# A change to a kernel

A Trainium2 kernel in Tile for eight cores. Each change is traced through the code before it is run; then its result is given, and at the end why.

## The inputs

From the reference program:

~~~python
kernel_name = 'mk_decoder_postln_d1_seqx_r4_56c701'
~~~

The reference program's inputs, by name, type and shape, before any split over the cores:

~~~text
x: bfloat16 [1, 2048, 256]
ctx_1024: bfloat16 [1, 1601, 256]
L0_attn_Wq: bfloat16 [64, 256]
L0_attn_Wk: bfloat16 [64, 256]
L0_attn_Wv: bfloat16 [64, 256]
L0_attn_Wo: bfloat16 [256, 64]
L0_xattn_Wq: bfloat16 [256, 1024]
L0_xattn_Wkv: bfloat16 [256, 2048]
L0_xattn_Wout: bfloat16 [1024, 256]
L0_xattn_bout: bfloat16 [256]
L0_ffn_w1_w: bfloat16 [1024, 256]
L0_ffn_w1_s: bfloat16 [1024]
L0_ffn_w2_w: bfloat16 [1024, 256]
L0_ffn_w2_s: bfloat16 [1024]
L0_ffn_h1_w: bfloat16 [1024, 1024]
L0_ffn_h1_s: bfloat16 [1024]
L0_ffn_h2_w: bfloat16 [1024, 1024]
L0_ffn_h2_s: bfloat16 [1024]
L0_ffn_w3_w: bfloat16 [256, 1024]
L0_ffn_w3_s: bfloat16 [256]
~~~

## The kernel

This version passes the check below.

~~~python
import numpy as np
import concourse.bass as bass
import concourse.tile as tile
from concourse import mybir
from concourse.expressions import smin
BF = mybir.dt.bfloat16
F32 = mybir.dt.float32
AF = mybir.ActivationFunctionType
OP = mybir.AluOpType
ET = mybir.EngineType
AX = ("core_a", "core_b", "hbm")
NCTX = 1601
D = 256
H = 1024
ROWS = 256
def _bf16(v):
    b = (int(np.float32(v).view(np.uint32)) + 0x8000) & 0xFFFF0000
    return float(np.uint32(b).view(np.float32))
EDEN = (_bf16(1e-6), _bf16(1e-6 - _bf16(1e-6)))
def input_shard_spec():
    return {"x": (None, AX, None), "L0_xattn_Wkv": (AX, None)}
def _table():
    t = np.zeros((8, 16), np.float32)
    for r in range(8):
        t[r, 0:8] = np.arange(8) < r
        t[r, 8] = -float(256 * r - min(256 * r, NCTX - 256))
        t[r, 9] = float(NCTX - 256 * r)
    return t
def kernel(tc, ins, outs):
    nc = tc.nc
    out = outs[0]
    x, ctx = ins["x"], ins["ctx_1024"]
    wq, wk, wv, wo = (ins["L0_attn_W" + c] for c in "qkvo")
    xwkv, xwout, xbout = ins["L0_xattn_Wkv"], ins["L0_xattn_Wout"], ins["L0_xattn_bout"]
    w1, w2, h1, h2, w3 = (ins["L0_ffn_%s_w" % n] for n in ("w1", "w2", "h1", "h2", "w3"))
    s1, s2, sh1, sh2, s3 = (ins["L0_ffn_%s_s" % n] for n in ("w1", "w2", "h1", "h2", "w3"))
    dep_sync = mybir.DependencyInfo(mybir.DependencyClass.Sync, mybir.DependencyReason.DATA)
    table = nc.inline_tensor(_table(), name="rank_table")
    with (
        tc.sbuf_pool(name="sb", bufs=1) as sb,
        tc.psum_pool(name="ps", bufs=1) as pp,
        tc.manual_schedule(engines={ET.PE, ET.Activation, ET.DVE, ET.Pool, ET.SP}),
    ):
        def bank(i, name, dt=F32):
            return pp.tile([128, 512 if dt == F32 else 1024], dt, name=name, tag="b%d" % i, bufs=1)
        def T(shape, dt, name, **kw):
            return sb.tile(shape, dt, name=name, **kw)
        def transpose(dst, src, n=128):
            nc.tensor.transpose(dst, src, ident[:, 0:n])
        dif = T([128, 2, ROWS], F32, "dif")
        nc.gpsimd.iota(dif[:], pattern=[[-128, 2], [1, ROWS]], base=0, channel_multiplier=-1,
                       allow_small_or_imprecise_dtypes=True)
        xo = T([128, 2, D], BF, "xo")
        nc.sync.dma_start(out=xo[:], in_=x[0].rearrange("(j p) d -> p j d", p=128))
        wn = T([128, 3, D], BF, "wn")
        for i, w in enumerate((wk, wv, wq)):
            nc.sync.dma_start(out=wn[0:64, i, :], in_=w[:, :])
        xwv = T([32, H], BF, "xwv")
        nc.gpsimd.dma_start(out=xwv[:], in_=xwkv[:, H : 2 * H])
        xwo = T([128, 8, D], BF, "xwo")
        def load_xwo(eng, a, b):
            eng.dma_start(out=xwo[:, a:b, :], in_=xwout[a * 128 : b * 128, :].rearrange("(b p) d -> p b d", p=128))
        load_xwo(nc.gpsimd, 0, 2)
        load_xwo(nc.gpsimd, 2, 4)
        load_xwo(nc.sync, 4, 8)
        won = T([128, 2, 128], BF, "won")
        nc.sync.dma_start(out=won[:, :, 0:64], in_=wo[:, :].rearrange("(j p) k -> p j k", p=128))
        win = [T([128, 8, D], BF, "win%d" % i) for i in range(2)]
        def load_win(i, a, b):
            return nc.sync.dma_start(out=win[i][:, a:b, :], in_=(w1, w2)[i][a * 128 : b * 128, :].rearrange(
                "(b p) d -> p b d", p=128))
        load_win(0, 0, 2)
        zt = T([128, 512], BF, "zt")
        nc.vector.memset(zt[:], 0.0)
        eps = T([128, 1], F32, "eps")
        nc.vector.memset(eps[:], 1e-5)
        junk = T([128, 1], F32, "junk")
        nc.scalar.activation(junk[:], eps[:], AF.Exp)
        pid = nc.scalar.partition_id()
        tab = T([128, 16], F32, "tab")
        nc.scalar.dma_start(out=tab[:], in_=table[bass.ds(pid, 1), :].to_broadcast([128, 16]))
        ctxa = T([128, 2, D], BF, "ctxa")
        nc.scalar.dma_start(out=ctxa[:], in_=ctx[0, bass.ds(smin(pid * 256, NCTX - 256), 256), :].rearrange(
            "(j p) d -> p j d", p=128))
        nc.vector.memset(wn[64:128], 0.0)
        ident = T([128, 128], BF, "ident")
        nc.vector.tensor_scalar(ident[:], dif[:, 0, 0:128], 0.0, None, op0=OP.is_equal)
        kf = T([128, 2, 128], BF, "kf")
        nc.vector.memset(kf[:, :, 64:128], 0.0)
        vo = T([128, 2, 65], BF, "vo")
        nc.vector.memset(vo[:, :, 64:65], 1.0)
        c128 = T([128, 128], BF, "c128")
        nc.vector.memset(c128[:], 1.0 / 128)
        ones = T([128, 128], BF, "ones")
        nc.vector.memset(ones[:], 1.0)
        nc.vector.memset(won[:, :, 64:128], 0.0)
        xwvT = T([128, 384], BF, "xwvT")
        nc.vector.memset(xwvT[:, 256:384], 0.0)
        qT = T([128, ROWS], BF, "qT")
        nc.vector.memset(qT[64:128, :], 0.0)
        imask = T([128, 8, 128], BF, "imask")
        nc.vector.memset(imask[:], 0.0)
        ex = T([128, 8, 66], BF, "ex")
        nc.vector.memset(ex[64:128, :, :], 0.0)
        bo = T([128, D], BF, "bo")
        nc.vector.memset(bo[:], 0.0)
        scn = T([128, 128], BF, "scn")
        nc.vector.memset(scn[:], 0.0)
        woT = T([65, D + 1], BF, "woT")
        eden = T([128, D + 1], BF, "eden")
        tri = T([128, 128], BF, "tri")
        mhalf = T([128, 1], F32, "mhalf")
        nc.gpsimd.memset(mhalf[:], -0.5)
        nc.sync.dma_start(out=bo[0:1, :], in_=xbout[None, :])
        exc = T([128, 8, 2], BF, "exc")
        M = T([128, 2, D], BF, "M")
        every = [T([128, 8, D], BF, "every%d" % j) for j in range(2)]
        pw = bank(7, "pw")
        def warm(n, cols=128):
            for _ in range(n):
                nc.tensor.matmul(pw[:, 0:cols], zt[:, 0:128], zt[:, 0:cols], start=True, stop=True)
        with tc.collective(
            replica_groups=[list(range(8))], shared_outs=[ex[:], exc[:], M[:]], sems=3
        ) as cc:
            warm(4, 512)
            warm(1)
            xoT = T([128, 2, ROWS], BF, "xoT")
            wT = T([128, 3, 2, 64], BF, "wT")
            px_ = [bank(k, "px_%d" % k, BF) for k in range(2)]
            pwT = [bank(2 + i, "pwT%d" % i, BF) for i in range(3)]
            def wtrans(i):
                for k in range(2):
                    transpose(pwT[i][:, k * 64 : k * 64 + 64], wn[:, i, k * 128 : k * 128 + 128], 64)
                nc.scalar.copy(wT[:, i].rearrange("p k c -> p (k c)"), pwT[i][:, 0:128])
            for k in range(2):
                for j in range(2):
                    transpose(px_[k][:, j * 128 : j * 128 + 128], xo[:, j, k * 128 : k * 128 + 128])
                nc.vector.tensor_copy(xoT[:, k, :], px_[k][:, 0:256])
            wtrans(0)
            warm(2, 176)
            wtrans(1)
            pk, pv = bank(5, "pk"), bank(6, "pv")
            for j in range(2):
                o = pk[:, j * 64 : j * 64 + 64]
                nc.tensor.matmul(o, c128[:], ones[:, 0:64], start=True, stop=False)
                for k in range(2):
                    nc.tensor.matmul(o, xoT[:, k, j * 128 : j * 128 + 128], wT[:, 0, k, :],
                                     start=False, stop=(k == 1))
            warm(1, 160)
            ke = T([128, 128], F32, "ke")
            nc.scalar.activation(ke[:], pk[:, 0:128], AF.Exp, bias=-1.0)
            for j in range(2):
                for k in range(2):
                    nc.tensor.matmul(pv[:, j * 64 : j * 64 + 64], xoT[:, k, j * 128 : j * 128 + 128],
                                     wT[:, 1, k, :], start=(k == 0), stop=(k == 1))
            nc.vector.memset(eden[:], 0.0)
            nc.vector.memset(eden[0:2, D : D + 1], EDEN[1])
            nc.vector.memset(eden[0:1, D : D + 1], EDEN[0])
            nc.vector.memset(woT[:], 0.0)
            nc.vector.memset(woT[64:65, D : D + 1], 1.0)
            nc.vector.tensor_scalar(tri[:], dif[:, 0, 0:128], 0.0, None, op0=OP.is_ge)
            nc.scalar.copy(vo[:, :, 0:64], pv[:, 0:128].rearrange("p (j c) -> p j c", j=2))
            nc.vector.scalar_tensor_tensor(kf[:, :, 0:64], ke[:].rearrange("p (j c) -> p j c", j=2), 1.0,
                                           pk[:, 0:128].rearrange("p (j c) -> p j c", j=2),
                                           op0=OP.min, op1=OP.max)
            wtrans(2)
            pxw = bank(3, "pxw", BF)
            for ib in range(8):
                nc.tensor.transpose(pxw[:, ib * 32 : ib * 32 + 32], xwv[:, ib * 128 : ib * 128 + 128],
                                    ident[0:32, 0:32])
            nc.scalar.copy(xwvT[:, 0:256], pxw[:, 0:256])
            pS = bank(2, "pS")
            for j in range(2):
                nc.tensor.matmul(pS[:, 0:65], kf[:, j, :], vo[:, j, :], start=(j == 0), stop=(j == 1))
            rm = T([128, 2], BF, "rm")
            nc.vector.tensor_scalar(rm[:], dif[:, :, 0], tab[:, 8:9], None, op0=OP.is_le)
            pay = T([64, 66], BF, "pay")
            nc.gpsimd.memset(pay[:], 0.0)
            paid = nc.vector.tensor_copy(pay[:, 0:65], pS[0:64, 0:65])
            sel = T([128, 2, ROWS], BF, "sel")
            nc.vector.tensor_scalar(sel[:], dif[:], tab[:, 8:9], None, op0=OP.is_equal)
            nc.gpsimd.tensor_tensor(imask[:, :, 0:64], ident[:, 0:64].unsqueeze(1).to_broadcast([128, 8, 64]),
                                    tab[:, 0:8].unsqueeze(2).to_broadcast([128, 8, 64]), op=OP.mult)
            cc.remote_dma_broadcast_einops(ex[0:64], pay[:], remote_sem=cc.sems[0], repeat="R p f -> S p R f")
            cc.wait_inc(cc.sems[0], 16, acquire=[ex[:]])
            def behind(load, inst):
                tc.add_manual_dep(load.ins, inst.ins.name, dep_sync, reason="the send goes first")
            behind(load_win(1, 0, 4), paid)
            load_win(0, 2, 4)
            for i, w in enumerate((s1, s2, sh1, sh2)):
                nc.sync.dma_start(out=scn[8 * i : 8 * i + 8, :], in_=w.rearrange("(b p) -> b p", p=128))
            pq = [bank(j, "pq%d" % j) for j in range(2)]
            qe = [T([64, 128], F32, "qe%d" % j) for j in range(2)]
            for j in range(2):
                o = pq[j][0:64, 0:128]
                nc.tensor.matmul(o, c128[:, 0:64], ones[:], start=True, stop=False)
                for k in range(2):
                    nc.tensor.matmul(o, wT[:, 2, k, :], xoT[:, k, j * 128 : j * 128 + 128],
                                     start=False, stop=(k == 1))
                nc.scalar.activation(qe[j][:], pq[j][0:64, 0:128], AF.Exp, bias=-1.0)
            nc.scalar.activation(junk[:], eps[:], AF.Sqrt)
            pkT = bank(4, "pkT", BF)
            for j in range(2):
                transpose(pkT[:, j * 128 : j * 128 + 128], kf[:, j, :])
            kT = T([128, ROWS], BF, "kT")
            for j in range(2):
                nc.vector.scalar_tensor_tensor(qT[0:64, j * 128 : j * 128 + 128], qe[j][:], 1.0,
                                               pq[j][0:64, 0:128], op0=OP.min, op1=OP.max)
            nc.vector.tensor_copy(kT[:], pkT[:, 0:256])
            cperm = ctxa[:].rearrange("p j (c b) -> p j b c", b=2)
            pc = bank(1, "pc")
            ctxT = T([128, 2, 2, ROWS], BF, "ctxT")
            def pc_mm(b):
                for j in range(2):
                    nc.tensor.matmul(pc[:, b * 256 : b * 256 + 256], cperm[:, j, b], sel[:, j, :],
                                     start=(j == 0), stop=(j == 1))
            psum_c = bank(6, "psum_c")
            for b in range(2):
                for j in range(2):
                    nc.tensor.matmul(psum_c[:, b : b + 1], cperm[:, j, b], rm[:, j : j + 1],
                                     start=(j == 0), stop=(j == 1))
            payc = T([128, 2], BF, "payc")
            nc.vector.tensor_copy(payc[:], psum_c[:, 0:2])
            cc.remote_dma_broadcast_einops(exc[:], payc[:], remote_sem=cc.sems[1], repeat="R p f -> S p R f")
            cc.wait_inc(cc.sems[1], 16, acquire=[exc[:]])
            pM = bank(3, "pM")
            for n, ib in enumerate((0, 1, 2, 3, 4, 5, 6, 7)):
                nc.tensor.matmul(pM[:, 0:256], xwvT[:, ib * 32 : ib * 32 + 128], xwo[:, ib, :],
                                 start=(n == 0), stop=(n == 7))
            mine = T([32, D], BF, "mine")
            mined = nc.scalar.copy(mine[:], pM[0:32, 0:256])
            thr = T([128, 1], F32, "thr")
            nc.vector.tensor_tensor(thr[:], tab[:, 9:10], dif[:, 0, 0:1], op=OP.add)
            late = T([128, ROWS], BF, "late")
            nc.vector.tensor_scalar(late[:], dif[:, 0, :], thr[:], None, op0=OP.is_ge)
            pwo = bank(2, "pwo", BF)
            for j in range(2):
                transpose(pwo[:, j * 128 : j * 128 + 128], won[:, j, :])
            nc.vector.tensor_copy(woT[0:64, 0:D], pwo[0:64, 0:D])
            pa0, pa1 = bank(5, "pa0"), bank(0, "pa1")
            aT = T([128, 3, 128], BF, "aT")
            nc.tensor.matmul(pa0[:, 0:128], kT[:, 0:128], qT[:, 0:128], start=True, stop=True)
            nc.tensor.matmul(pa1[:, 0:128], kT[:, 0:128], qT[:, 128:256], start=True, stop=True)
            nc.tensor.matmul(pa1[:, 128:256], kT[:, 128:256], qT[:, 128:256], start=True, stop=True)
            nc.vector.tensor_tensor(aT[:, 0, :], pa0[:, 0:128], tri[:], op=OP.mult)
            pP = bank(4, "pP")
            for r in range(8):
                nc.tensor.matmul(pP[:, 0:65], imask[:, r, :], ex[:, r, 0:65], start=(r == 0), stop=(r == 7))
            S = T([128, 65], BF, "S")
            nc.vector.tensor_copy(S[:], pP[:, 0:65])
            nc.vector.tensor_copy(aT[:, 1, :], pa1[:, 0:128])
            nc.vector.tensor_tensor(aT[:, 2, :], pa1[:, 128:256], tri[:], op=OP.mult)
            pc_mm(0)
            pc_mm(1)
            nc.scalar.copy(ctxT[:, 0], pc[:, 0:512].rearrange("p (b s) -> p b s", b=2))
            banks_w = {(0, 0): 2, (1, 0): 1, (0, 1): 6, (1, 1): 5, (0, 2): 2, (1, 2): 1, (0, 3): 6, (1, 3): 5}
            w1T = T([128, 2, H], BF, "w1T")
            w2T = T([128, 2, H], BF, "w2T")
            def glu_weights(i, q, out_dve=False):
                p = bank(banks_w[i, q], "pww", BF)
                for k in range(2):
                    for o in range(2):
                        transpose(p[:, k * 256 + o * 128 : k * 256 + o * 128 + 128],
                                  win[i][:, 2 * q + o, k * 128 : k * 128 + 128])
                args = (w1T, w2T)[i][:, :, q * 256 : q * 256 + 256], p[:, 0:512].rearrange("p (k o) -> p k o", k=2)
                if out_dve:
                    return lambda: nc.vector.tensor_copy(*args)
                nc.scalar.copy(*args)
            glu_weights(0, 0)
            pn = [bank((6, 5)[j], "pn%d" % j) for j in range(2)]
            po = [bank((4, 0)[j], "po%d" % j) for j in range(2)]
            def eden_mm(j):
                nc.tensor.matmul(po[j][:, 0 : D + 1], ones[:], eden[:], start=True, stop=False)
            nc.tensor.matmul(pn[0][0:65, 0:128], S[:], qT[:, 0:128], start=True, stop=False)
            nc.tensor.matmul(pn[0][0:65, 0:128], vo[:, 0, :], aT[:, 0, :], start=False, stop=True)
            eden_mm(0)
            nc.tensor.matmul(pn[1][0:65, 0:128], S[:], qT[:, 128:256], start=True, stop=False)
            for t in range(2):
                nc.tensor.matmul(pn[1][0:65, 0:128], vo[:, t, :], aT[:, 1 + t, :], start=False, stop=(t == 1))
            meanT = T([128, 2], F32, "meanT")
            nT = [T([65, 128], BF, "nT%d" % j) for j in range(2)]
            eden_mm(1)
            for j in range(2):
                nc.vector.tensor_copy(nT[j][:], pn[j][0:65, 0:128])
                if j == 0:
                    nc.vector.tensor_reduce(meanT[:], exc[:].rearrange("p r c -> p c r"),
                                            axis=mybir.AxisListType.X, op=OP.add)
                nc.tensor.matmul(po[j][:, 0 : D + 1], nT[j][:], woT[:], start=False, stop=True)
            cc.remote_dma_broadcast_einops(M[:], mine[:], remote_sem=cc.sems[2],
                                           repeat="R (q b) d -> S (R q) b d", sizes={"b": 2})
            cc.wait_inc(cc.sems[2], 16, acquire=[M[:]])
        behind(load_win(0, 4, 8), mined)
        load_win(1, 4, 8)
        s3b = T([128, D], BF, "s3b")
        nc.sync.dma_start(out=s3b[:], in_=s3[None, :].to_broadcast([128, D]))
        h1T = T([128, 8, H], BF, "h1T")
        h2T = T([128, 8, H], BF, "h2T")
        w3T = T([128, 8, D], BF, "w3T")
        for w, wT_, a, b in ((h1, h1T, 0, 256), (h1, h1T, 256, 512), (h1, h1T, 512, 1024),
                             (h2, h2T, 0, 512), (h2, h2T, 512, 1024)):
            nc.sync.dma_start_transpose(out=wT_[:, :, a:b], in_=w[a:b, :])
        nc.sync.dma_start_transpose(out=w3T[:], in_=w3[:, :])
        def mean_rows():
            for b in range(2):
                nc.gpsimd.tensor_scalar(ctxT[:, 1, b, :], late[:], meanT[:, b : b + 1], 1.0 / NCTX,
                                        op0=OP.mult, op1=OP.mult)
        x1 = [T([128, D], F32, "x1_%d" % j) for j in range(2)]
        z = [T([128, D], BF, "z%d" % j) for j in range(2)]
        x2 = T([128, 2, D], BF, "x2")
        x2T = T([128, 2, ROWS], BF, "x2T")
        e1, rs = ([T([128, 1], F32, "%s%d" % (n, j)) for j in range(2)] for n in ("e1", "rs"))
        mv, st = {}, {}
        def bn_st(src, tag):
            st[tag] = T([128, 6], F32, tag + "st")
            nc.vector.bn_stats(st[tag][:], src)
        def bn_ag(tag):
            mv[tag] = T([128, 2], F32, tag + "mv")
            nc.vector.bn_aggr(mv[tag][:], st[tag][:])
            return mv[tag][:, 1:2]
        def bn(src, tag, between=None):
            bn_st(src, tag)
            if between:
                between()
            return bn_ag(tag)
        def rsqrt_pool(dst, var, add):
            nc.vector.tensor_scalar(dst[:], var, add, None, op0=OP.add)
            nc.gpsimd.tensor_tensor(dst[:], dst[:], mhalf[:], op=OP.pow)
        def x1_(j):
            nc.vector.scalar_tensor_tensor(x1[j][:], xo[:, j, :], po[j][:, D : D + 1], po[j][:, 0:D],
                                           op0=OP.mult, op1=OP.add)
        def e1_(j):
            nc.scalar.activation(e1[j][:], po[j][:, D : D + 1], AF.Square, scale=float(np.sqrt(1e-5)))
        def z_(j):
            nc.vector.scalar_tensor_tensor(z[j][:], x1[j][:], rs[j][:], px[j][:, 0:256], op0=OP.mult, op1=OP.add)
        def x2_(j):
            nc.vector.tensor_scalar(x2[:, j, :], z[j][:], mv["b%d" % j][:, 0:1], rs[j][:],
                                    op0=OP.subtract, op1=OP.mult)
        def x2T_(j, b, act):
            js = slice(j * 128, j * 128 + 128)
            pt = bank(b, "pt%d" % j, BF)
            for k in range(2):
                transpose(pt[:, k * 128 : k * 128 + 128], x2[:, j, k * 128 : k * 128 + 128])
            (nc.scalar.copy if act else nc.vector.tensor_copy)(x2T[:, :, js], pt[:, 0:256].rearrange("p (k s) -> p k s", k=2))
        px = [bank(3, "px0"), bank(4, "px1")]
        def px_mm(j, h):
            if h == 0:
                nc.tensor.matmul(px[j][:, 0:256], ones[:], bo[:], start=True, stop=False)
            for b in range(2):
                nc.tensor.matmul(px[j][:, 0:256], ctxT[:, h, b, j * 128 : j * 128 + 128], M[:, b, :],
                                 start=False, stop=(h == 1 and b == 1))
        mean_rows()
        x1_(0)
        e1_(0)
        va = bn(x1[0][:], "a0")
        glu_weights(1, 0)
        glu_weights(0, 1)
        px_mm(0, 0)
        nc.scalar.activation(rs[0][:], va, AF.Sqrt, bias=e1[0][:])
        glu_weights(1, 1)
        px_mm(0, 1)
        x1_(1)
        e1_(1)
        glu_weights(0, 2)
        px_mm(1, 0)
        px_mm(1, 1)
        nc.vector.reciprocal(rs[0][:], rs[0][:])
        bn_st(x1[1][:], "a1")
        z_(0)
        nc.scalar.activation(rs[1][:], bn_ag("a1"), AF.Sqrt, bias=e1[1][:])
        glu_weights(1, 2)
        bn_st(z[0][:], "b0")
        nc.vector.reciprocal(rs[1][:], rs[1][:])
        nc.scalar.activation(rs[0][:], bn_ag("b0"), AF.Sqrt, bias=eps[:])
        nc.scalar.activation(junk[:], eps[:], AF.Silu)
        z_(1)
        psc = bank(0, "psc", BF)
        transpose(psc[:, 0:32], scn[:], 32)
        sc = T([128, 32], F32, "sc")
        out03 = glu_weights(0, 3, True)
        out13 = glu_weights(1, 3, True)
        nc.vector.reciprocal(rs[0][:], rs[0][:])
        x2_(0)
        nc.vector.tensor_copy(sc[:], psc[:, 0:32])
        bn_st(z[1][:], "b1")
        warm(10, 256)
        x2T_(0, 0, False)
        rsqrt_pool(rs[1], bn_ag("b1"), 1e-5)
        out03()
        out13()
        order = [3, 0, 2, 1, 4, 6, 5, 7]
        def nb():
            order.append(order.pop(0))
            return order[-1]
        ha = T([128, 8, ROWS], BF, "ha")
        hb = T([128, 8, ROWS], BF, "hb")
        hc = T([128, 8, ROWS], BF, "hc")
        def glu(os, s):
            n = s.stop - s.start
            for o in os:
                pg = bank(nb(), "pg")
                for i, wT_ in enumerate((w1T, w2T)):
                    for k in range(2):
                        nc.tensor.matmul(pg[:, i * n : i * n + n], wT_[:, k, o * 128 : o * 128 + 128],
                                         x2T[:, k, s], start=(k == 0), stop=(k == 1))
                sg = T([128, 256], F32, "sg", tag="sg", bufs=8)
                nc.scalar.activation(sg[:, 0:n], pg[:, 0:n], AF.Silu, scale=sc[:, o : o + 1])
                nc.vector.scalar_tensor_tensor(ha[:, o, s], pg[:, n : 2 * n], sc[:, 8 + o : 9 + o], sg[:, 0:n],
                                               op0=OP.mult, op1=OP.mult)
        def hidden_mm(ph, wT_, src, o, s):
            for k in range(8):
                nc.tensor.matmul(ph, wT_[:, k, o * 128 : o * 128 + 128], src[:, k, s], start=(k == 0), stop=(k == 7))
        def hidden_out(ph, dst, so, o, s):
            nc.scalar.activation(dst[:, o, s], ph, AF.Gelu, scale=sc[:, so + o : so + o + 1])
        def hidden(wT_, src, dst, so, os, s):
            for o in os:
                ph = bank(nb(), "ph")[:, 0 : s.stop - s.start]
                hidden_mm(ph, wT_, src, o, s)
                hidden_out(ph, dst, so, o, s)
        def last(cc, j):
            py = bank(nb(), "py")[:, 0:256]
            nc.tensor.matmul(py, ident[:], x2[:, j, :], start=True, stop=False)
            for k in range(8):
                nc.tensor.matmul(py, hc[:, k, j * 128 : j * 128 + 128], w3T[:, k, :], start=False, stop=(k == 7))
            r3 = T([128, 1], F32, "r3%d" % j)
            rsqrt_pool(r3, bn(py, "c%d" % j), 1e-5)
            y = T([128, D], BF, "y%d" % j)
            nc.vector.tensor_scalar(y[:], py, mv["c%d" % j][:, 0:1], r3[:], op0=OP.subtract, op1=OP.mult)
            cc.remote_dma_broadcast_einops(every[j][:], y[:], remote_sem=cc.sems[j],
                                           repeat="R p f -> S p R f")
            cc.wait_inc(cc.sems[j], 16, acquire=[every[j][:]])
            nc.sync.dma_start(out=out[0].rearrange("(r j p) d -> j p r d", r=8, p=128)[j], in_=every[j][:])
        half = [slice(0, 128), slice(128, 256)]
        glu(range(3), half[0])
        x2_(1)
        glu(range(3, 6), half[0])
        x2T_(1, 7, False)
        glu(range(6, 8), half[0])
        glu(range(8), half[1])
        hidden(h1T, ha, hb, 16, range(8), half[0])
        hidden(h1T, ha, hb, 16, range(8), half[1])
        nc.vector.tensor_tensor(w3T[:], w3T[:], s3b[:].unsqueeze(1).to_broadcast([128, 8, D]), op=OP.mult)
        with tc.collective(
            replica_groups=[list(range(8))], shared_outs=[every[0][:], every[1][:]], sems=2
        ) as cc:
            hidden(h2T, hb, hc, 24, range(8), half[0])
            last(cc, 0)
            hidden(h2T, hb, hc, 24, range(8), half[1])
            last(cc, 1)
~~~

## The check

Each version is built for the chip and then run in the instruction-level simulator with its race detector on. The run must end, and the outputs must be finite and agree with the reference within bounds. A version can fail by a data race, a semaphore race, a deadlock, NaN or inf, wrong values, a read of memory that it has not written, or a refusal by the build. The simulator fills memory that was never written with NaN and refuses most reads of bytes that still belong to an earlier tile. Tile gives a tile its slot at its first write; tiles of one tag take their slots in the order in which the code first writes them, while other ready work may be reordered; a deadlock over slots is found when the kernel is built.

## Change 1, to the kernel above

~~~diff
--- before.py
+++ after.py
@@ -353,56 +353,60 @@
         e1_(0)
         va = bn(x1[0][:], "a0")
         glu_weights(1, 0)
+        nc.scalar.activation(rs[0][:], va, AF.Sqrt, bias=e1[0][:])
         glu_weights(0, 1)
         px_mm(0, 0)
-        nc.scalar.activation(rs[0][:], va, AF.Sqrt, bias=e1[0][:])
-        glu_weights(1, 1)
         px_mm(0, 1)
         x1_(1)
         e1_(1)
-        glu_weights(0, 2)
+        glu_weights(1, 1)
         px_mm(1, 0)
         px_mm(1, 1)
+        glu_weights(0, 2)
         nc.vector.reciprocal(rs[0][:], rs[0][:])
+        z_(0)
         bn_st(x1[1][:], "a1")
-        z_(0)
+        bn_st(z[0][:], "b0")
         nc.scalar.activation(rs[1][:], bn_ag("a1"), AF.Sqrt, bias=e1[1][:])
+        nc.scalar.activation(rs[0][:], bn_ag("b0"), AF.Sqrt, bias=eps[:])
         glu_weights(1, 2)
-        bn_st(z[0][:], "b0")
-        nc.vector.reciprocal(rs[1][:], rs[1][:])
-        nc.scalar.activation(rs[0][:], bn_ag("b0"), AF.Sqrt, bias=eps[:])
-        nc.scalar.activation(junk[:], eps[:], AF.Silu)
-        z_(1)
         psc = bank(0, "psc", BF)
         transpose(psc[:, 0:32], scn[:], 32)
         sc = T([128, 32], F32, "sc")
-        out03 = glu_weights(0, 3, True)
+        glu_weights(0, 3)
         out13 = glu_weights(1, 3, True)
+        nc.vector.reciprocal(rs[1][:], rs[1][:])
+        z_(1)
         nc.vector.reciprocal(rs[0][:], rs[0][:])
         x2_(0)
+        bn_st(z[1][:], "b1")
+        warm(8, 256)
+        nc.scalar.activation(rs[1][:], bn_ag("b1"), AF.Sqrt, bias=eps[:])
+        nc.scalar.activation(junk[:], eps[:], AF.Silu)
+        x2T_(0, 0, False)
         nc.vector.tensor_copy(sc[:], psc[:, 0:32])
-        bn_st(z[1][:], "b1")
-        warm(10, 256)
-        x2T_(0, 0, False)
-        rsqrt_pool(rs[1], bn_ag("b1"), 1e-5)
-        out03()
         out13()
-        order = [3, 0, 2, 1, 4, 6, 5, 7]
+        nc.vector.reciprocal(rs[1][:], rs[1][:])
+        x2_(1)
+        order = [3, 4, 2, 1, 6, 5, 0, 7]
         def nb():
             order.append(order.pop(0))
             return order[-1]
+        pair = [None]
         ha = T([128, 8, ROWS], BF, "ha")
         hb = T([128, 8, ROWS], BF, "hb")
         hc = T([128, 8, ROWS], BF, "hc")
         def glu(os, s):
             n = s.stop - s.start
             for o in os:
-                pg = bank(nb(), "pg")
+                if o % 2 == 0:
+                    pair[0] = bank(nb(), "pg")
+                pg = pair[0][:, o % 2 * 2 * n : (o % 2 + 1) * 2 * n]
                 for i, wT_ in enumerate((w1T, w2T)):
                     for k in range(2):
                         nc.tensor.matmul(pg[:, i * n : i * n + n], wT_[:, k, o * 128 : o * 128 + 128],
                                          x2T[:, k, s], start=(k == 0), stop=(k == 1))
-                sg = T([128, 256], F32, "sg", tag="sg", bufs=8)
+                sg = T([128, 128], F32, "sg", tag="sg", bufs=8)
                 nc.scalar.activation(sg[:, 0:n], pg[:, 0:n], AF.Silu, scale=sc[:, o : o + 1])
                 nc.vector.scalar_tensor_tensor(ha[:, o, s], pg[:, n : 2 * n], sc[:, 8 + o : 9 + o], sg[:, 0:n],
                                                op0=OP.mult, op1=OP.mult)
@@ -430,9 +434,7 @@
             cc.wait_inc(cc.sems[j], 16, acquire=[every[j][:]])
             nc.sync.dma_start(out=out[0].rearrange("(r j p) d -> j p r d", r=8, p=128)[j], in_=every[j][:])
         half = [slice(0, 128), slice(128, 256)]
-        glu(range(3), half[0])
-        x2_(1)
-        glu(range(3, 6), half[0])
+        glu(range(6), half[0])
         x2T_(1, 7, False)
         glu(range(6, 8), half[0])
         glu(range(8), half[1])
~~~

### Trace

1. The diff, in its order.
   - The `rs[0]` Sqrt moves up between `glu_weights(1, 0)` and `glu_weights(0, 1)`. `glu_weights(1, 1)` and `glu_weights(0, 2)` move later. Banks 6, 5, 2.
   - `z_(0)` goes before `bn_st(x1[1])`. `bn_st(z[0])` and its Sqrt into `rs[0]` go before `glu_weights(1, 2)`. The `rs[1]` reciprocal and `z_(1)` go after the `(1, 3)` transposes.
   - `glu_weights(0, 3)` evacuates on ScalarE instead of through `out03`. Bank 6.
   - `bn_st(z[1])` and `warm(8, 256)` move before the copy into `sc`. The `b1` root is a Sqrt plus reciprocal instead of `rsqrt_pool`.
   - `x2T_(0, 0, False)` now stands before `nc.vector.tensor_copy(sc[:], psc[:, 0:32])`. Both tiles involved, `pt0` and `psc`, carry tag `b0`.
   - `x2_(1)` moves before the GLU. `order` becomes `[3, 4, 2, 1, 6, 5, 0, 7]`.
   - `glu` puts two outputs in one bank through `pair`. `sg` shrinks to `[128, 128]`.
   - `glu(range(3))` and `glu(range(3, 6))` merge.

2. Does the moved Sqrt read ready data? `va` comes from `bn(x1[0][:], "a0")`, which is traced earlier, and `e1_(0)` is on ScalarE before it. The first reciprocal of `rs[0]` still follows. Closed.

3. Do the weight banks still turn over? Bank 6 holds `pn0`, whose reader `tensor_copy(nT[0])` is far above, then `pww` (0,1), copied by ScalarE inside its call, then (0,3), copied inside its call. Bank 5 holds `pn1`, then (1,1), then (1,3), which `out13()` reads. Bank 2 holds (0,0), then (0,2). Bank 1 holds (1,0), then (1,2). Each ScalarE copy precedes in code the next tile of its bank. Closed by the copy inside `glu_weights`.

4. Is `rs[0]` overwritten before its reader? The sequence is reciprocal, `z_(0)` reading `rs[0][:]`, `bn_st(z[0])`, then Sqrt writing `rs[0]` from `bn_ag("b0")`, then reciprocal, then `x2_(0)`. The read precedes the rewrite, and Tile orders it across engines. For `rs[1]`: Sqrt of `a1`, reciprocal, `z_(1)`, Sqrt of `b1` with bias `eps`, reciprocal, `x2_(1)`. That is variance plus 1e-5, rooted and inverted, the same value as the replaced `rsqrt_pool`. Closed in value.

5. Are the residual banks free? `px[1]` is in bank 4 after `po[0]`, read by `x1_(0)` and `e1_(0)` above. `psc` is in bank 0 after `po[1]`, read by `x1_(1)` and `e1_(1)` above. Both readers come before the new writers. Closed.

6. Does bank 0 pass from `psc` to `pt0`? The tag is `"b%d" % i` with `bufs=1`, so there is one slot. The order of the lines after the change is:
   - PE: `transpose(psc[:, 0:32], scn[:], 32)`, first write of `psc`, takes the slot.
   - DVE: reciprocals, `z_(1)`, `x2_(0)`, `bn_st(z[1])`, then `bn_ag("b1")`.
   - PE: `warm(8, 256)`, then in `x2T_(0, 0, False)` the two transposes into `pt = bank(0, "pt0", BF)`, first write of `pt0`.
   - DVE: the copy of `pt[:, 0:256]` into `x2T`.
   - DVE: `nc.vector.tensor_copy(sc[:], psc[:, 0:32])`.

   The slot cannot go to `pt0` until `psc` has had its last access, and that access is the `sc` copy. So the first `pt0` transpose waits for the `sc` copy.

7. Can the `sc` copy run first? It is a VectorE instruction written after the VectorE copy out of `pt0`. The kernel is inside `tc.manual_schedule(engines={ET.PE, ET.Activation, ET.DVE, ET.Pool, ET.SP})`, which names VectorE among the engines whose order is the written one. The Trainium skill's PSUM page states that the VectorE queue is strict FIFO, so the chip does not pull the later copy forward either. The `pt0` copy needs the transposes, the transposes need the slot, the slot needs the `sc` copy, and the `sc` copy stands behind the `pt0` copy. That is a cycle of PE and VectorE. Before the change the `sc` copy stood before `warm(10, 256)` and `x2T_(0, 0, False)`, so the slot was free by then.

8. Is there another path out of the cycle? `bank(0, ...)` offers no second buffer, and the `act` argument is `False`, so the evacuation is on VectorE and not on ScalarE. Had it been ScalarE, the VectorE copy could have gone ahead; as written it cannot. Only a scheduler free to hoist ready VectorE work over its written place would avoid it, which the `manual_schedule` line speaks against.

9. The paired GLU banks. With n = 128, o = 0 uses columns 0:256 and o = 1 uses 256:512 of one 2 KiB bank, exactly 512 fp32. Each group runs start to stop over two matmuls before the next begins. The `start` of a later group clears only the written bits of the bank and not the data, so finished sums stay. ScalarE reading the even half while PE writes the odd half is one tile in one bank, which Tile serializes. o = 6 and 7 of `half[0]` open a new pair, since 6 is even. Last trip: o = 7 uses 256:512 again. Closed.

10. The new `order`. Trips: bank 3 (`px0`, read by `z_(0)`), 4 (`px1`, read by `z_(1)`), 2; then `pt1` in bank 7 after `pw`, which only `warm` writes; then bank 1 for o = 6, 7. `half[1]` takes 6, 5, 0, 7; bank 5 is read by `out13()` and bank 7 by the `pt1` copy, both written earlier. Closed.

11. `sg` at `[128, 128]` F32 is sliced `0:n` with n = 128, so it fits exactly. `sc` is written before the first GLU reads it in code order. Closed.

12. Weighing: values, bias, pairs and bank rotation hold. The one fault is bank 0: `pt0` needs the slot that `psc` keeps until a VectorE copy queued behind the reader of `pt0`. It holds on every schedule that keeps VectorE's written order, and the forecast is that the build finds this slot deadlock first.

Verdict before the run: it deadlocks (chance of passing: 7 in 100).

### Result

The version deadlocked.

~~~text
concourse.bass_interp.DeadlockException: Deadlock detected!
Tile pt0_476 (needed by I-477, InstMatmult from kernel.py::49) is waiting for a slot of tag 'b0' of pool 'ps' (bufs=1); all of that tag's slots are held by psc_444.
If the tiles on a line above must be live at the same time, raise bufs= for their tag or give some of them another tag.
Core 0, ins I-478, InstMatmult from kernel.py::49 deadlocked waiting for instruction I-477, InstMatmult from kernel.py::49 to start in instruction I-478
Core 0, ins I-479, InstTensorCopy from kernel.py::343 deadlocked waiting for instruction I-477, InstMatmult from kernel.py::49 to complete in instruction I-479
Core 0, ins I-479, InstTensorCopy from kernel.py::343 deadlocked waiting for instruction I-478, InstMatmult from kernel.py::49 to complete in instruction I-479
Core 0, ins I-480, InstTensorCopy from kernel.py::387 deadlocked waiting for instruction I-479, InstTensorCopy from kernel.py::343 to start in instruction I-480
Core 0, ins I-481, InstTensorCopy from kernel.py::267 deadlocked waiting for instruction I-480, InstTensorCopy from kernel.py::387 to start in instruction I-481
Core 0, ins I-482, InstReciprocal from kernel.py::389 deadlocked waiting for instruction I-481, InstTensorCopy from kernel.py::267 to start in instruction I-482
Core 0, ins I-483, InstTensorScalarPtr from kernel.py::336 deadlocked waiting for instruction I-482, InstReciprocal from kernel.py::389 to complete in instruction I-483
Core 0, ins I-488, InstMatmult from kernel.py::407 deadlocked waiting for instruction I-479, InstTensorCopy from kernel.py::343 to complete in instruction I-488
Core 0, ins I-488, InstMatmult from kernel.py::407 deadlocked waiting for instruction I-478, InstMatmult from kernel.py::49 to start in instruction I-488
Core 0, ins I-489, InstMatmult from kernel.py::407 deadlocked waiting for instruction I-479, InstTensorCopy fr
~~~

## Trying a fix

Steps 6 and 7 found this fault: `pt0_476`, needed by I-477, waits for tag `b0` held by `psc_444`; the copy into `sc`, I-480, stands behind the `x2T` copy I-479. Swapping the two lines releases `psc` first. No other printed bank repeats this slip.

~~~diff
--- before.py
+++ after.py
@@ -384,6 +384,6 @@
         nc.scalar.activation(rs[1][:], bn_ag("b1"), AF.Sqrt, bias=eps[:])
         nc.scalar.activation(junk[:], eps[:], AF.Silu)
+        nc.vector.tensor_copy(sc[:], psc[:, 0:32])
         x2T_(0, 0, False)
-        nc.vector.tensor_copy(sc[:], psc[:, 0:32])
         out13()
         nc.vector.reciprocal(rs[1][:], rs[1][:])
~~~

The `sc` copy then needs only the earlier `psc` transpose and earlier VectorE work, so bank 0 is free before `pt0`. No tile or space is added. Bank 5 still drains through `out13()` before its next tile, and the paired GLU tiles fill 512 fp32 columns exactly. The remaining risk is a fault in the pairing or the new rotation that the deadlock hid; recounting shows none. Chance of passing: 92 in 100.

The patched version passed the check.

The run confirms the cure: with the `sc` copy ahead of `x2T_(0, 0, False)`, the build and the check both go through; it was not run on a chip. The swap adds no more order than the single slot already asks for, and gives up only the late place of that copy. Step 8 points to another cure, untested: evacuating `pt0` on ScalarE with `act` set to `True`.

## Why change 1 failed

The deciding rule comes from the code and the message: a one-buffer tag is freed only after its tile's last reader, and `manual_schedule` with `ET.DVE` keeps VectorE in written order. Before the change, the `sc` copy stood ahead of `x2T_(0, 0, False)`, and that order protected these lines.

On a chip. The build stops while the instructions are being ordered, so no program exists and nothing reaches a chip.

The trace in hindsight. Steps 6 and 7 decided the case and hold: the single `b0` slot, the `sc` copy as the last reader of `psc`, and its place behind the `pt0` copy on VectorE.

Step 8 left open whether a scheduler might hoist ready VectorE work; the deadlock shows that it did not. The bank reuse in steps 3, 5, 9 and 10 was run in the patched version, which passed as a whole, and no second fault appeared behind the deadlock. No run tested the pairing or the new `order` alone.

To carry over. When a reorder moves the last reader of a tile in a `bufs=1` tag past the first write of the next tile of that tag, check whether that reader now queues, on a manually scheduled engine, behind an instruction that needs the new tile, directly or through other instructions. With more buffers the same holds once every slot of the tag is held.
